# A change to a kernel

A Trainium2 kernel in Tile. Each change is traced through the code before it is run; then its result is given, and at the end why.

## The inputs

From the reference program:

~~~python
kernel_name = 'mk_gnn_preln_d1_gnn_r8_e6f850'
def setup_inputs(seed: int=0):
    np.random.seed(seed)
    _w = jnp.asarray
    def _rec_inputs():
        import jax
        import jax.numpy as jnp
        _gk = jax.random.key(seed)
        x = -0.000202 + 1 * jax.random.normal(jax.random.fold_in(_gk, 1), (12500, 128), jnp.float32)
        _s = jax.random.randint(jax.random.fold_in(_gk, 2), (200000,), 0, 12500, jnp.int32)
        _d = jax.random.randint(jax.random.fold_in(_gk, 3), (200000,), 0, 12500, jnp.int32)
        _loop = jnp.arange(12500, dtype=jnp.int32)
        src = jnp.concatenate([_s, _d, _loop])
        dst = jnp.concatenate([_d, _s, _loop])
        _o = jnp.argsort(dst, stable=True)
        src = src[_o]
        dst = dst[_o]
        edge_attr_20 = -8.62073e-06 + 0.999901 * jax.random.normal(jax.random.fold_in(_gk, 12), (412500, 20), jnp.float32)
        edge_weight = jax.random.uniform(jax.random.fold_in(_gk, 13), (412500,), jnp.float32, 0.0, 0.999999)
        return (x, src, dst, edge_attr_20, edge_weight)
    x, src, dst, edge_attr_20, edge_weight = _rec_inputs()
    def _L0_gnn_setup():
        import jax, jax.numpy as jnp
        import numpy as np
        N_ATOMS = 6250
        N_EDGES = 200000
        N_ATOM_BASIS = 128
        N_RBF = 20
        N_FILTERS = 128
        LOG2 = 0.6931471805599453
        def ssp(x):
            return jax.nn.softplus(x) - LOG2
        key = jax.random.key(seed)
        ks = jax.random.split(key, 16)
        x = jax.random.normal(ks[0], (N_ATOMS, N_ATOM_BASIS), dtype=jnp.float32)
        f_ij = jax.random.normal(ks[1], (N_EDGES, N_RBF), dtype=jnp.float32)
        rcut_ij = jax.random.uniform(ks[2], (N_EDGES,), dtype=jnp.float32)
        idx_i = jnp.sort(jax.random.randint(ks[3], (N_EDGES,), 0, N_ATOMS))
        idx_j = jax.random.randint(ks[4], (N_EDGES,), 0, N_ATOMS)
        s = lambda fi: 1.0 / np.sqrt(fi)
        W_in2f = jax.random.normal(ks[5], (N_ATOM_BASIS, N_FILTERS), dtype=jnp.float32) * s(N_ATOM_BASIS)
        W_f1 = jax.random.normal(ks[6], (N_RBF, N_FILTERS), dtype=jnp.float32) * s(N_RBF)
        b_f1 = jnp.zeros((N_FILTERS,), dtype=jnp.float32)
        W_f2 = jax.random.normal(ks[7], (N_FILTERS, N_FILTERS), dtype=jnp.float32) * s(N_FILTERS)
        b_f2 = jnp.zeros((N_FILTERS,), dtype=jnp.float32)
        W_o1 = jax.random.normal(ks[8], (N_FILTERS, N_ATOM_BASIS), dtype=jnp.float32) * s(N_FILTERS)
        b_o1 = jnp.zeros((N_ATOM_BASIS,), dtype=jnp.float32)
        W_o2 = jax.random.normal(ks[9], (N_ATOM_BASIS, N_ATOM_BASIS), dtype=jnp.float32) * s(N_ATOM_BASIS)
        b_o2 = jnp.zeros((N_ATOM_BASIS,), dtype=jnp.float32)
        return {'x': x, 'f_ij': f_ij, 'rcut_ij': rcut_ij, 'idx_i': idx_i, 'idx_j': idx_j, 'W_in2f': W_in2f, 'W_f1': W_f1, 'b_f1': b_f1, 'W_f2': W_f2, 'b_f2': b_f2, 'W_o1': W_o1, 'b_o1': b_o1, 'W_o2': W_o2, 'b_o2': b_o2}
    _L0_gnn_all = _L0_gnn_setup()
    _L0_gnn_in = {k: v for k, v in _L0_gnn_all.items() if k in ('W_in2f', 'W_f1', 'b_f1', 'W_f2', 'b_f2', 'W_o1', 'b_o1', 'W_o2', 'b_o2')}
    del _L0_gnn_all
    return {'x': x, 'src': src, 'dst': dst, 'edge_attr_20': edge_attr_20, 'edge_weight': edge_weight, 'L0_gnn_W_in2f': _L0_gnn_in['W_in2f'], 'L0_gnn_W_f1': _L0_gnn_in['W_f1'], 'L0_gnn_b_f1': _L0_gnn_in['b_f1'], 'L0_gnn_W_f2': _L0_gnn_in['W_f2'], 'L0_gnn_b_f2': _L0_gnn_in['b_f2'], 'L0_gnn_W_o1': _L0_gnn_in['W_o1'], 'L0_gnn_b_o1': _L0_gnn_in['b_o1'], 'L0_gnn_W_o2': _L0_gnn_in['W_o2'], 'L0_gnn_b_o2': _L0_gnn_in['b_o2']}
~~~

## The kernel

This version passes the check below. Parts that the changes do not touch are left out, as marked.

~~~python
from contextlib import ExitStack
import concourse.bass as bass
import concourse.tile as tile
from concourse import mybir
from concourse.ap import dram_disjoint_views
from concourse.masks import make_identity
from concourse._compat import with_exitstack
F32 = mybir.dt.float32
BF16 = mybir.dt.bfloat16
F16 = mybir.dt.float16
I32 = mybir.dt.int32
AF = mybir.ActivationFunctionType
ALU = mybir.AluOpType
PSUM = bass.MemoryType.PSUM
P = 128
TG = 16
CH = 512
NCHUNK = TG * P // CH
QT = CH // P
SEGS = (105, 36, 30, 19, 8, 4)
XK = 300
RW = P + 1
VIEWS = 16
BG = 8
ZR = 8
ZN = 1
WR = 42
PK = 2
HOLD = 16
WARM = 12
BACK = 8
SBP = 2
SBD = 2
UT = 9
BIG = float(1 << 11)
EPS = 1e-5
FIRST = 64
NEAR = 2 * P
SORT = (tuple(29 + i * 23 // 20 * 4 for i in range(43)) + tuple(range(225, 397, 4))
        + tuple(range(401, 505, 4)))
NS = len(SORT)
GR = 9
GJ = 3
EX = 16
SB3 = 3
MB = 8
EARLY = BACK
LATE = 66
FROM = 430
SW = 107
SF = 44
PRE = 8
def ceil_div(a, b):
    return -(-a // b)
# ... lines 55 to 79 left out
):
    nc = tc.nc
    N, D = x.shape
    NG = f_t.shape[0]
    RBF = w_f1.shape[0]
    FR = RBF * NCHUNK
    NT = NG * TG
    assert D == P and src_t.shape == (P, NT)
    NTILE = ceil_div(N, P)
    SUMT = ceil_div(N + P, P)
    parts = next(n for n in range(3, SUMT + 1) if SUMT % n == 0)
    const = ctx.enter_context(tc.tile_pool(name="const", bufs=1))
    NBLK = NTILE
    NFLAG = 6 * len(SEGS) + 9
    QB = QT * NBLK
    assert sum(SEGS) == NG
    NCH = ceil_div(n_edges, CH)
    LAST = ceil_div(n_edges - (NCH - 1) * CH, P)
    class Segment:
        def __init__(self, k):
            self.g0 = sum(SEGS[:k])
            self.c0 = self.g0 * NCHUNK
            self.c1 = min((self.g0 + SEGS[k]) * NCHUNK, NCH)
            own = [c * CH * N // n_edges for c in (self.c0, self.c1)]
            self.b0 = max(0, own[0] - P // 2) // (P * BG) * BG
# ... lines 105 to 109 left out
            def low(m):
                return max(0, int(m - 5 * m ** 0.5)) // ZR * ZR
            self.low = low(mean)
            self.low_last = low(mean * (N % P or P) / P)
            self.rows = self.row(NBLK)
            self.table = tc.dram_tile([self.rows, RW], F32, name=f"slots{k}")
# ... lines 116 to 118 left out
        def tiles(self, b):
            return self.T + (self.b0 <= b < self.b1)
        def row(self, b):
            return (b * self.T + min(max(b - self.b0, 0), self.b1 - self.b0)) * P
    def sbuf(name, shape, dtype=F32):
        return const.tile(shape, dtype, name=name)
    def spread(t, n):
        return t[:, None, :].to_broadcast([t.shape[0], n, P])
    QN = QT * P
    NQ = ceil_div(N, QN)
    NC = NG * NCHUNK
    NPART = ceil_div(NC, P)
    WP = 3 * WR
# ... lines 132 to 147 left out
    before = sbuf("before", [P, P])
# ... lines 149 to 154 left out
    after = sbuf("after", [P, P], F16)
# ... lines 156 to 179 left out
    ln = ctx.enter_context(tc.tile_pool(name="ln", bufs=2))
    state = ctx.enter_context(tc.tile_pool(name="state", bufs=1))
    early_room = state.tile([P, NTILE * P], F32, name="early_room", tag="agg")
# ... lines 183 to 192 left out
    NP = NC // PK
    heads = [slice(0, FIRST // PK), slice(FIRST // PK, NP)]
    shifts = [sbuf(f"shift{i}", [1, h.stop - h.start], I32) for i, h in enumerate(heads)]
    def early_row(k):
        return early_room[0:1, rows_at + k * NC:rows_at + k * NC + NP]
    first = early_row(0).bitcast(I32)
    base, last_w, strays, kept_in = (early_row(k) for k in range(1, 5))
    def load_x(q, lo=0, hi=QT):
        if q == 0:
            xb = ln.tile([P, QT, P], F32, name="xb")
# ... lines 203 to 205 left out
        n = min(QT, NTILE - q * QT)
        full = min(n, N // P - q * QT)
        xb = ln.tile([P, QT, P], F32, name="xb")
        if full < n:
            nc.vector.memset(xb[:, full:n, :], 0.0)
            nc.sync.dma_start(xb[:N % P, full, :], x[q * QN + full * P:N, :])
        if full:
            nc.sync.dma_start(xb[:, :full, :], x[q * QN:q * QN + full * P, :]
                              .rearrange("(c p) f -> p c f", p=P))
        return xb
    def first_load(i):
        h = heads[i]
        nc.sync.dma_start(first[:, h], dst_c[h.start * PK:h.stop * PK:PK, 0:1]
                          .rearrange("c o -> o c"))
    def runs(i):
        h = heads[i]
        c0 = h.start
        while c0 < h.stop:
            t = table_of[c0 * PK]
            c1 = next((c for c in range(c0, h.stop) if table_of[c * PK] != t), h.stop)
            yield c0, c1, t
            c0 = c1
    def bounds(i, engine):
        for c0, c1, t in runs(i):
            engine.memset(base[:, c0:c1], float(tables[t][0]))
            engine.memset(last_w[:, c0:c1], float(tables[t][1] - WR))
            yield
# ... lines 233 to 249 left out
    def part_load(k):
        c0, n = parts_c[k]
        nc.sync.dma_start(dc[k][:n, :], dst_c[c0:c0 + n, :])
        nc.sync.dma_start(d0_i[k][:n, :], dst_c[c0:c0 + n:PK, 0:1][:, None, :]
                          .to_broadcast([n // PK, PK, 1]))
    def relative(k, engine=nc.vector):
        n = parts_c[k][1]
        d0 = ln.tile([P, 1], F32, name="d0")
        engine.tensor_copy(d0[:n, :], d0_i[k][:n, :])
        if k == 0:
            engine.memset(d0[:SBP, :], 0.0)
        engine.tensor_scalar(rel[:n, k, :], dc[k][:n, :], d0[:n, :], None, op0=ALU.subtract)
    def rel_store(k):
        c0, n = parts_c[k]
        nc.sync.dma_start(rel_d[c0:c0 + n, :], rel[:n, k, :])
    def ranges(psum):
        ends = ln.tile([P, 2, NPART], F32, name="ends", bufs=1)
# ... lines 267 to 278 left out
        worst = ln.tile([P, 1], F32, name="worst_rel", bufs=1)
# ... lines 280 to 283 left out
    def direct(c, n=1):
        nc.sync.dma_start(dst_b[:, c * CH:(c + n) * CH],
                          dst_c[c:c + n, :].rearrange("c e -> (c e)")[None, :]
                          .to_broadcast([P, n * CH]))
# ... lines 288 to 326 left out
        nc.vector.scalar_tensor_tensor(after, ident, BIG, after, op0=ALU.mult, op1=ALU.add)
        nc.vector.tensor_scalar(rest_of, after, -1.0, 1.0, op0=ALU.mult, op1=ALU.add)
    def biases(psum):
        nc.vector.tensor_scalar(nbf1, bf1, -1.0, None, op0=ALU.mult)
        b12 = psum[:, 0, :]
        nc.tensor.matmul(b12, bf1.to_broadcast([P, P]), wf2, start=True, stop=True)
        nc.vector.tensor_add(bf12, b12, bf2)
    def late_loads():
        nc.sync.dma_start(wo1, w_o1)
        nc.sync.dma_start(wo2, w_o2)
        nc.sync.dma_start(bo1, b_o1[:, None])
        nc.sync.dma_start(bo2, b_o2[None, :].to_broadcast([P, P]))
    def late_biases(psum):
        nc.vector.tensor_scalar(nbo1, bo1, -1.0, None, op0=ALU.mult)
        b12 = psum[:, 0, :]
        nc.tensor.matmul(b12, bo1.to_broadcast([P, P]), wo2, start=True, stop=True)
        nc.vector.tensor_add(bo2, b12, bo2)
# ... lines 344 to 346 left out
    def make_h(q, psum, lo=0, hi=QT, hb=None, apart=False):
# ... lines 348 to 354 left out
        st = ln.tile([P, QT, 6], F32, name="st")
        mv = ln.tile([P, QT, 2], F32, name="mv")
# ... lines 357 to 361 left out
        rs = ln.tile([P, QT], F32, name="rs")
# ... lines 363 to 365 left out
        ve = ln.tile([P, QT], F32, name="ve")
        nc.vector.tensor_scalar(ve[:, ts], mv[:, ts, 1], EPS, -0.5, op0=ALU.add, op1=ALU.mult)
        r2 = ln.tile([P, QT], F32, name="r2")
# ... lines 369 to 381 left out
        xT = ln.tile([P, QT, P], F32, name="xT")
# ... lines 383 to 389 left out
        if hb is None:
            hb = ln.tile([P, QT, 3, P], BF16, name="hb")
# ... lines 392 to 417 left out
    def softplus_parts(a, r, z, bias):
        nc.scalar.activation(a, z, AF.Abs, bias=bias)
        nc.scalar.activation(r, z, AF.Relu, bias=bias)
    def softplus_end(a, r):
        softplus_logs(a)
        nc.vector.tensor_add(r, r, a)
    def softplus_logs(a):
        nc.scalar.activation(a, a, AF.Exp, scale=-1.0)
        nc.scalar.activation(a, a, AF.Ln, bias=half, scale=0.5)
    def x_pieces(t0, n):
        n0 = t0 * P
        full = min(n, N // P - t0)
        rest = N - n0 - full * P if full < n else 0
        pieces = []
        if full:
            pieces.append((P, slice(0, full), slice(n0, n0 + full * P)))
        if rest:
            pieces.append((rest, slice(full, n), slice(n0 + full * P, N)))
        return pieces
    def x_load(xo, pieces):
        for p, cs, rows in pieces:
            nc.sync.dma_start(xo[:p, cs, :], x[rows, :].rearrange("(c p) f -> p c f", p=p))
    def x_bias(xo, pieces, engine=nc.vector, b=bo2):
        for p, cs, rows in pieces:
            xi = xo[:p, cs, :]
            engine.tensor_add(xi, xi, spread(b[:p, :], xi.shape[1]))
    def finish(t0, n, sT, quad, psum, z, xo=None, v=None):
        pieces = x_pieces(t0, n)
        if xo is None:
            xo = quad.tile([P, QT, P], F32, name="xo", bufs=6)
# ... lines 448 to 451 left out
        a_n = quad.tile([P, CH], F32, name="a_out", tag="a", bufs=3)[:, :n * P]
        r_n = quad.tile([P, CH], F32, name="r_out", tag="r", bufs=3)[:, :n * P]
# ... lines 454 to 458 left out
        if v is None:
            v = psum.tile([P, QT, P], F32, name="v_out", tag="v", bufs=3)
# ... lines 461 to 470 left out
    def anyway(edge, quad, psum):
        none = edge.tile([P, SUMT // parts * P], F32, name="none", bufs=1)
# ... lines 473 to 476 left out
        with tc.For_i(0, NG, 1) as g:
            f = edge.tile([P, CH], F32, name="f")
# ... lines 479 to 482 left out
            for name, t in (("src", src_t), ("dst", dst_t)):
                e = edge.tile([P, TG], I32, name=name)
                nc.sync.dma_start(e, t[:, bass.ds(g * TG, TG)])
                ends.append(e)
            rcut = edge.tile([P, TG], F32, name="rcut")
            nc.sync.dma_start(rcut, rcut_t[:, bass.ds(g * TG, TG)])
            src = edge.tile([P, TG], F32, name="src_f")
            nc.vector.tensor_copy(src, ends[0])
            a = edge.tile([P, NCHUNK, CH], F32, name="a")
            r = edge.tile([P, NCHUNK, CH], F32, name="r")
            for c in range(NCHUNK):
                z = psum.tile([P, 2, CH], F32, name="z")[:, 0, :]
# ... lines 495 to 498 left out
            count = edge.tile([P, TG], F32, name="count")
            other = edge.tile([P, TG], F32, name="other")
            row = edge.tile([P, TG], I32, name="row")
            for t in range(TG):
                c, i = divmod(t, QT)
                nodes = psum.tile([P, P], F32, name="nodes")
                nc.tensor.transpose(nodes, src[:, t:t + 1].to_broadcast([P, P]), ident)
                same = quad.tile([P, P], F32, name="same")
                nc.vector.tensor_scalar(same, nodes, src[:, t:t + 1], rcut[:, t:t + 1],
                                        op0=ALU.is_equal, op1=ALU.mult)
                mark = quad.tile([P, P], F32, name="mark")
# ... lines 510 to 518 left out
                near = quad.tile([P, 3, P], BF16, name="near")
# ... lines 520 to 522 left out
                v = psum.tile([P, P], F32, name="v", bufs=3)
                nc.tensor.matmul(v, r[:, c, i * P:(i + 1) * P], wf2, start=True, stop=True)
                hg = quad.tile([P, P], F32, name="hg")
                nc.vector.tensor_add(hg, near[:, 1, :], near[:, 2, :])
                nc.vector.tensor_add(hg, hg, near[:, 0, :])
                m = quad.tile([P, P], F32, name="m")
                nc.vector.tensor_add(m, v, bf2)
                nc.vector.tensor_mul(m, m, hg)
                acc = psum.tile([P, P], F32, name="acc")
                nc.tensor.matmul(acc, same, m, start=True, stop=True)
                o = quad.tile([P, P], F32, name="o")
# ... lines 534 to 537 left out
        for t0 in range(0, NTILE, QT):
            n = min(QT, NTILE - t0)
            o = quad.tile([P, QT, P], F32, name="s_out")
            nc.sync.dma_start(o[:, :n, :], sums[t0 * P:(t0 + n) * P, :].rearrange("(c p) f -> p c f", p=P))
            tps = psum.tile([P, QT, P], F32, name="t_out", tag="nodes")
            for i in range(n):
                nc.tensor.transpose(tps[:, i, :], o[:, i, :], ident)
            sT = quad.tile([P, QT, P], F32, name="sT")
            nc.scalar.activation(sT[:, :n, :], tps[:, :n, :], AF.Copy)
            z = psum.tile([P, 2, CH], F32, name="z_out", tag="z")[:, 0, :]
            for _ in finish(t0, n, sT[:, :n, :].rearrange("p c f -> p (c f)"), quad, psum, z):
                pass
    with tc.tile_pool(name="edge", bufs=2) as edge, tc.tile_pool(
        name="quad", bufs=3
    ) as quad, tc.tile_pool(name="state_ps", bufs=1, space=PSUM) as state_ps:
        NB = 2
        SB = 8
        counts = state_ps.tile([P, CH], F32, name="counts")
        free = counts[:, :QB]
        count_ps = counts[:, QB:QB + P // 2].bitcast(BF16)
        z_ps = [state_ps.tile([P, CH], F32, name=f"z{i}") for i in range(2)]
        free_v = free.rearrange("p (b t) -> p t b", t=QT)
        def bank(name):
            return state_ps.tile([P, QT, P], F32, name=name)
# ... lines 562 to 564 left out
        def clear(seg):
            todo = []
            def put(b, e, low):
                half = seg.tiles(b) * P // 2
                v = seg.views[VIEWS][seg.row(b):seg.row(e), :].rearrange(
                    "(r c) f -> r (c f)", c=half)
                for q in range(0, 2 * (e - b), P):
                    n = min(P, 2 * (e - b) - q)
                    for r in range(low, half - low, ZN * ZR):
                        w = min(ZN * ZR, half - low - r)
                        todo.append((
                            v[q:q + n, r * RW:(r + w) * RW].rearrange("r (k f) -> r k f", f=ZR * RW),
                            zero[:n, None, :].to_broadcast([n, w // ZR, ZR * RW])))
            full = (NBLK - 1) // BG * BG
            for b, e in ((0, seg.b0), (seg.b0, min(seg.b1, full)), (seg.b1, full)):
                if b < e:
                    put(b, e, seg.low)
            for b in range(full, NBLK):
                low = seg.low if b < NBLK - 1 else seg.low_last
                half = seg.tiles(b) * P // 2
# ... lines 585 to 591 left out
        def covered(inst, back=0):
            if len(sigs) > back + FREE:
                tc.add_manual_dep(inst.ins, sigs[-1 - back].ins.name,
                                  mybir.DependencyInfo(mybir.DependencyClass.Sync,
                                                       mybir.DependencyReason.DATA),
                                  reason="one signal of TensorE for all of a step")
            return inst
        sigs = []
        def behind(inst, k, i):
            if k - BACK >= 0:
                tc.add_manual_dep(inst.ins, puts[k - BACK][i],
                                  mybir.DependencyInfo(mybir.DependencyClass.Sync,
                                                       mybir.DependencyReason.DATA),
                                  reason="pace of the scatters")
        class Columns:
            def __init__(self, seg, i):
                self.seg = seg
                g = seg.g0 + i * SB
                self.w = w = min(SB, ceil_div(seg.c1, NCHUNK) - g) * TG
                cols = slice(g * TG, g * TG + w)
                self.src_i = edge.tile([P, SB * TG], I32, name="src_i", bufs=3)
                nc.sync.dma_start(self.src_i[:, :w], src_t[:, cols])
                self.rcut = edge.tile([P, SB * TG], F32, name="rcut", bufs=3)
                nc.sync.dma_start(self.rcut[:, :w], rcut_t[:, cols])
                self.work = self.pieces()
            def edges(self):
                w, src_i = self.w, self.src_i
                part = edge.tile([P, SB * TG], I32, name="part")
# ... lines 620 to 622 left out
                self.blk = edge.tile([P, SB * TG], F32, name="blk", bufs=3)
                nc.vector.tensor_copy(self.blk[:, :w], part[:, :w])
                yield
                self.blk16 = edge.tile([P, SB * TG], BF16, name="blk16", bufs=3)
# ... lines 627 to 631 left out
                self.place = edge.tile([P, SB * TG], F32, name="place", bufs=3)
                nc.vector.tensor_copy(self.place[:, :w], src_i[:, :w])
                yield
            def starts(self, engine=nc.vector, lo=0, hi=None):
                seg = self.seg
                hi = hi or self.w
                blk, w = self.blk[:, lo:hi], hi - lo
                row = edge.tile([P, 3, SB * TG], F32, name="row_of", bufs=1)
# ... lines 640 to 655 left out
                if lo == 0:
                    self.start = edge.tile([P, SB * TG], F32, name="start", bufs=3)
# ... lines 658 to 668 left out
            def pieces(self):
                yield from self.edges()
                yield from self.starts()
        all_columns = {}
        later = []
        def columns_of(seg, i):
            key = segs.index(seg), i
            if key not in all_columns:
                all_columns[key] = Columns(seg, i)
            return all_columns[key]
        class Group:
            def __init__(self, g):
                self.g = g
                self.seg = next(s for s in segs if s.g0 * NCHUNK <= g * NCHUNK < s.c1)
                self.n = min(NCHUNK, NCH - g * NCHUNK)
                if g % NB == 0:
                    f = edge.tile([P, NB, CH], F32, name="f")
# ... lines 686 to 694 left out
                self.rel = edge.tile([P, NCHUNK, CH], BF16, name="rel", bufs=4)
# ... lines 696 to 703 left out
            def feed(self, b, queue):
                queue.dma_start(kept["f"][:FR, b, :],
                                f_t[self.g + b].rearrange("j k n -> (j k) n"))
            def near_by(self):
                g, rows = self.g, P if self.g * NCHUNK < SBP else WP
                c0 = SBD if g == 0 else 0
                nc.sync.dma_start(self.rel[:rows, c0:, :],
                                  rel_d[g * NCHUNK + c0:(g + 1) * NCHUNK, :][None, :, :]
                                  .to_broadcast([rows, NCHUNK - c0, CH]))
            def rows(self, c):
# ... lines 714 to 725 left out
                at = k // PK - heads[i].start
                if not kept.get("starts"):
                    top = tables[t][1]
                    n = next((n for n in range(1, HOLD) if at + n == shifts[i].shape[1]
                              or tables[table_of[k + n * PK]][1] != top), HOLD)
                    _, starts = nc.values_load_multi_w_load_instructions(
                        shifts[i][0:1, at:at + n], engines=[mybir.EngineType.SP],
# ... lines 733 to 736 left out
                self.near[c] = edge.tile([WP, P], BF16, name="near", bufs=8)
# ... lines 738 to 740 left out
            def sorted_load(self, c, s):
                t = edge.tile([P, 2 * CH + 4 * QT], BF16, name="sorted", bufs=2)
                nc.sync.dma_start(t[:63, CH:2 * CH], s_rows[s * SW + SF:(s + 1) * SW, :])
                nc.sync.dma_start(t[:WP, :CH], s_rows[s * SW:s * SW + WR, :][:, None, :]
                                  .to_broadcast([WR, 3, CH]))
                cols = t[:, 2 * CH:].bitcast(F32)
                nc.sync.dma_start(cols, s_cols[s * P:(s + 1) * P, :])
                self.sorted[c] = t[:63, CH:2 * CH], t[:WP, :CH], cols
            def col(self, t):
                return t[:, self.at]
            def hidden(self, c, n=2):
                for k in range(c, c + n):
                    if k in self.sorted:
                        for i in range(3):
                            kept["mm"] = nc.tensor.matmul(z_ps[k % 2], wst[:, i, :],
                                                          self.sorted[k][0],
                                                          start=i == 0, stop=i == 2)
                        continue
                    kept["mm"] = nc.tensor.matmul(z_ps[k % 2], wf1z[:FR, k, :], self.f[:FR],
                                                  start=True, stop=True)
            def hidden_log(self, c, n=2):
                for k in range(c, c + n):
                    self.a[k] = quad.tile([P, CH], F32, name="a", bufs=3)
                    nc.scalar.activation(self.a[k], z_ps[k % 2], AF.Abs, bias=bf1)
                    softplus_logs(self.a[k])
            def hidden_end(self, c, n=2):
                for k in range(c, c + n):
                    self.r[k] = quad.tile([P, CH], F32, name="r", bufs=3)
                    nc.vector.scalar_tensor_tensor(self.r[k], z_ps[k % 2], nbf1, self.a.pop(k),
                                                   op0=ALU.max, op1=ALU.add)
            def blocks(self, c):
# ... lines 772 to 775 left out
                inb = quad.tile([P, NBLK, QT], F16, name="inb", bufs=4)
                nc.vector.tensor_tensor(
# ... lines 778 to 780 left out
                    op=ALU.is_equal)
                if self.g * NCHUNK + c == NCH - 1 and LAST < QT:
                    nc.vector.memset(inb[:, :, LAST:], 0.0)
                self.inb[c] = inb.rearrange("p b t -> p (b t)")
            def rank(self, c):
                seg = self.seg
                if c == 0:
                    self.top = edge.tile([P, TG], F32, name="top")
                    self.slot = edge.tile([P, TG], I32, name="slot", bufs=8)
# ... lines 790 to 798 left out
            def rank_end(self, c):
# ... lines 800 to 808 left out
                elif k == seg.cleared - 1 and seg.cleared > seg.c0:
                    later.append(self.cleared_limits(self.used(c)))
                if c == self.n - 1 or self.g < SLOW:
                    w = slice(c * QT if self.g < SLOW else 0, (c + 1) * QT)
                    top = self.top[:, w]
# ... lines 814 to 819 left out
            def pass_on(self):
                nc.tensor.matmul(free, rest_of, kept["inb"], start=False, stop=False,
                                 skip_group_check=True)
            def used(self, c):
                used = state.tile([1, QT, NBLK], F32, name="used")
                nc.vector.scalar_tensor_tensor(
                    used, kept["inb"][0:1, :].rearrange("p (b t) -> p t b", t=QT), 1.0 - BIG,
                    free_v[0:1], op0=ALU.mult, op1=ALU.add)
                return used
            def cleared_limits(self, used):
                seg = self.seg
                self.limit(6 * len(segs), ALU.is_gt, seg.low, used[:, :, :NBLK - 1])
                yield
                self.limit(6 * len(segs) + 1, ALU.is_gt, seg.low_last, used[:, :, NBLK - 1:])
# ... lines 834 to 849 left out
            def limit(self, k, op, bound, used):
                ext = state.tile([1, 1], F32, name="ext")
                nc.vector.tensor_reduce(ext, used, axis=mybir.AxisListType.XY,
                                        op=ALU.max if op == ALU.is_gt else ALU.min)
                nc.vector.tensor_scalar(bad[:, k:k + 1], ext, float(bound), None, op0=op)
            def window(self, c):
                k = self.g * NCHUNK + c
                if k in SORT:
                    self.at_w = self.sorted[c][1]
                    return
                n, of_row = (P, pidx) if k < SBP else (WP, prow)
                rel = dst_b[:, k * CH:(k + 1) * CH] if k < SBD else self.rel[:n, c, :]
                at = quad.tile([P, CH], BF16, name="at")
                nc.vector.tensor_scalar(at[:n, :], rel, of_row[:n, :], None, op0=ALU.is_equal)
                self.at_w = at[:n, :]
            def bias(self, c, at=0):
                v = v_free.pop(at)
                if "parts" in kept:
                    kept["mm"] = nc.tensor.matmul(v, ones_b.to_broadcast([P, P]),
                                                  spread(bias_w, QT), start=True, stop=False,
                                                  skip_group_check=True)
                    return v
                nc.scalar.activation(v, spread(bf12, QT), AF.Copy)
                return v
            def value(self, c, v):
                r = self.r.pop(c)
                k = self.g * NCHUNK + c - 1
                for i in range(QT):
                    mm = nc.tensor.matmul(v[:, i, :], r[:, i * P:(i + 1) * P], wf2,
                                          start=False, stop=True, skip_group_check=True)
                    if i in (1, 2):
                        behind(mm, k, k % 2 + 2 * (i - 1))
                kept["mm"] = mm
                return v
# ... lines 884 to 903 left out
            def picked(self, c, ps):
                hg = quad.tile([P, QT, P], F32, name="hg")
# ... lines 906 to 912 left out
                o = quad.tile([P, QT, RW], F32, name="o", bufs=BACK)
# ... lines 914 to 920 left out
            def message(self, c, v, hg):
                nc.vector.tensor_mul(self.o[c][:, :, :P], v, hg)
            def scatter(self, c, after=None):
# ... lines 924 to 933 left out
                for i in range(LAST if self.g * NCHUNK + c == NCH - 1 else QT):
# ... lines 935 to 942 left out
                    if i == 0 and after is not None:
                        tc.add_manual_dep(
# ... lines 945 to 948 left out
                    if i == 0 and self.g * NCHUNK + c == self.seg.cleared:
                        for name in self.seg.clears:
                            tc.add_manual_dep(
# ... lines 952 to 955 left out
        class Collect:
            def __init__(self, seg, extra=()):
# ... lines 958 to 960 left out
                while b < NBLK:
                    T = seg.tiles(b)
                    n = next(n for n in (4, 2, 1) if n == 1 or n * T <= UT and b % n == 0
                             and b + n <= NBLK and seg.tiles(b + n - 1) == T
                             and not any(i in extra for i in range(b, b + n)))
# ... lines 966 to 972 left out
            def tiles(self, b):
                return self.seg.tiles(b) + (GR if b in self.extra else 0)
            def gathers(self, u):
                b, _, t0, _ = self.units[u]
                return t0 == self.seg.tiles(b)
            def gather(self, u):
                assert "idx" in kept
                m = edge.tile([P, UT, RW], F32, name="m", bufs=MB)
                b = self.units[u][0]
                load = nc.gpsimd.indirect_dma_start(
                    out=m.rearrange("p t f -> p (t f)")[:, :GR * RW], out_offset=None,
                    in_=s_msgs[:, :],
                    in_offset=bass.IndirectOffsetOnAxis(ap=idx[:, b:b + 1], axis=0))
                covered(load, 0)
                self.m[u] = m
            def load(self, u):
                if u >= len(self.units) or self.gathers(u):
                    return
                b, nb, t0, nt = self.units[u]
                T, r = self.seg.tiles(b), self.seg.row(b)
                m = edge.tile([P, UT, RW], F32, name="m", bufs=MB)
# ... lines 994 to 1000 left out
            def compare(self, u, engine=nc.vector):
                _, nb, _, nt = self.units[u]
                n = nb * nt
                to = edge.tile([P, UT, P], F32, name="to", bufs=4)
# ... lines 1005 to 1021 left out
            def add(self, u, j0=0, j1=None):
# ... lines 1023 to 1028 left out
                for j in range(j0, j1):
# ... lines 1030 to 1033 left out
                    kept["mm"] = nc.tensor.matmul(
                        self.acc[b // QT][:, i, :], m[:, j, :P], to[:, j, :],
                        start=t == 0, stop=t == self.tiles(b) - 1)
                    if t == self.tiles(b) - 1 and (i == QT - 1 or b == NBLK - 1):
                        self.done.append(b)
                        owed.append(self)
            def room(self, q):
                kept["turn"] = kept.get("turn", -1) + 1
                if "rest" in kept and kept["turn"] % 3 == 2:
                    return v_ps[0]
                assert "idx" in kept or kept["turn"] % 2 == 0
                return banks[kept["turn"] % (3 if "rest" in kept else 2)]
            def ends(self, u):
                b0, nb, t0, nt = self.units[u]
                b = b0 + nb - 1
                return t0 + nt == self.tiles(b) and (b % QT == QT - 1 or b == NBLK - 1)
            def keep(self):
                for b in self.done:
                    b0 = b // QT * QT
                    acc = self.acc.pop(b // QT)
                    if "agg" not in kept:
                        kept["agg"] = state.tile([P, NBLK, P], F32, name="agg")
                    sums_b = kept["agg"][:, b0:b + 1, :]
                    if self.seg is segs[0]:
                        nc.scalar.activation(sums_b, acc[:, :b + 1 - b0, :], AF.Copy)
                    else:
                        nc.vector.tensor_add(sums_b, sums_b, acc[:, :b + 1 - b0, :])
                self.done = []
        def sorting():
# ... lines 1063 to 1065 left out
            def room(name, ring, n):
                shape = [P, UT, RW] if ring == "m" else [P, UT, P]
                t = edge.tile(shape, F32, name=name, tag=ring, bufs=n)
                return t.rearrange("p t f -> p (t f)")
# ... lines 1070 to 1101 left out
            def load(i):
                s0 = i * SB3
                n = min(SB3, NS - s0)
                if n > 0:
                    nc.sync.dma_start(f_in[i % 2][:, :n * QT, :],
                                      s_f[:, s0 * QT:(s0 + n) * QT, :])
# ... lines 1108 to 1166 left out
            def mark(s):
                nc.vector.tensor_tensor(
                    inb, count_ps[:, None, :nb].to_broadcast([P, QT, nb]),
                    blk[:, s * QT:(s + 1) * QT, None].to_broadcast([P, QT, nb]),
                    op=ALU.is_equal)
            def columns():
                for j in range(QT):
                    nc.tensor.matmul(bank[:, 408 + 2 * j:410 + 2 * j], rows[:SW, j * P:(j + 1) * P],
                                     pick2[:SW, :], start=True, stop=True)
            def columns_end(s):
                nc.scalar.activation(xs, bank[:, 408:408 + 2 * QT], AF.Copy)
                nc.sync.dma_start(s_cols[s * P:(s + 1) * P, :], xs)
            mark(0)
            for s in range(NS):
# ... lines 1181 to 1217 left out
                nc.vector.tensor_scalar(hot[0][:, 0, :], iota, pos[:, 0:1], None, op0=ALU.is_equal)
                if not kept.get("tabled"):
                    yield "end"
                for t in range(1, QT):
# ... lines 1222 to 1238 left out
        def indices():
            nb = NBLK
            bank = banks[1].rearrange("p t f -> p (t f)")
            lo = 10960
            full = state_room[:nb, lo:lo + P]
            ranks = state_room[:nb, lo + P:lo + P + GJ * NS].rearrange("p (j s) -> p j s", s=NS)
            lo += P + GJ * NS
# ... lines 1246 to 1263 left out
            for j in range(2, GJ + 1):
                nc.vector.scalar_tensor_tensor(extra, n_t, float(GR * j), extra,
                                               op0=ALU.is_gt, op1=ALU.add)
            nc.vector.scalar_tensor_tensor(full[:, :NS], places[:nb, :NS], float(CH), start,
                                           op0=ALU.mult, op1=ALU.add)
            yield
            nc.tensor.matmul(r0, extra, tri[:NS, :NS], start=True, stop=True)
            nc.tensor.matmul(total, extra, ones16[:NS, :], start=True, stop=True)
            for j in range(1, GJ + 1):
                nc.vector.tensor_scalar(junk[:, j - 1, :], nall, float(GR * j), None, op0=ALU.is_gt)
                nc.vector.tensor_scalar(values[:, j - 1, :], full[:, :NS], GR * j - dummy, None,
                                        op0=ALU.add)
            yield
# ... lines 1277 to 1283 left out
            nc.tensor.matmul(bank[:1, 484:485], over[:, 0:1], ones[:nb, :], start=True, stop=True)
            nc.vector.memset(full[:, NS:], 0.0)
            yield
            nc.vector.tensor_copy(bad[:, 6 * len(segs) + 2:6 * len(segs) + 3], bank[:1, 484:485])
            for r in range(EX):
                nc.vector.scalar_tensor_tensor(junk, ranks, float(r + 1), values,
                                               op0=ALU.is_equal, op1=ALU.mult,
                                               accum_out=full[:, NS + r:NS + r + 1])
                if r % 3 == 2:
                    yield
            nc.vector.tensor_scalar(full[:, NS:], full[:, NS:], dummy, None, op0=ALU.add)
            yield
            nc.tensor.transpose(bank[:, :nb], full, ident[:nb, :nb])
            nc.vector.tensor_copy(idx, bank[:, :nb])
            kept["idx"] = True
        def presorts():
            yield from sorting()
            yield from indices()
        groups = {}
        NEXT = table_of.index(1) - 1
        LC, PIECES = 20, 2
        LG, LW, LR, LZ, LL, EZ = 12, 6, 6, 4, 3, 2
        DELAY, BEYOND = BACK + 1, 10
        HEAD, SLOW, FREE, RA, RB = 8, 5, 12, 2, 6
        STAGES, ROWS = (1,3,2,0,0,0,1,1,1,1), {2:NEXT,12:NCH}
        def of(k):
            return groups[k // NCHUNK], k % NCHUNK
        hgs, ats, vs, bs = {}, {}, {}, {}
        owed = []
        made = {}
        def part(name, upto, make):
            for j in range(made.get(name, -1) + 1, min(upto, NCH - 1) + 1):
                make(*of(j))
                made[name] = j
        def rows(g, c):
            g.rows(c)
        def blocks(g, c):
            g.blocks(c)
        def hidden(g, c):
            assert made.get("end", -1) >= g.g * NCHUNK + c - 2
            g.hidden(c, 1)
        def hidden_log(g, c):
            g.hidden_log(c, 1)
        def hidden_end(g, c):
            g.hidden_end(c, 1)
        def window(g, c):
            g.window(c)
            ats[g.g * NCHUNK + c] = g.at_w
        def group(j):
            if j not in groups and j < NG:
                groups[j] = Group(j)
        def ranks(j):
            if 0 <= j < NCH and j not in SORT:
                g, c = of(j)
                g.rank(c)
                yield
                g.rank_end(c)
        tops, ps = [], {}
        waiting = []
        LAG, PACED = 1, 24
        def ahead(k):
            return k + min(LR, RA + max(k, 0) // RB)
        ORDER, FIRST_ORDER = "TMHPRXEBCKSAVUZWJL", "MTBHVPWENISLJZRU"
        LATE_ORDER, LATER = "EMTBCKHAVSPIWJZRLU", 430
        def step(k, units=(), order=None):
            def has(j):
                return 0 <= j < NCH
            def message(j):
                if j in vs:
                    g, c = of(j)
                    g.message(c, vs[j], hgs.pop(j))
                    v_free.append(vs.pop(j))
                    waiting.append(j)
                    scatter()
            def scatter():
                while waiting:
                    j = waiting[0]
                    paced = PACED <= j and k < NCH - PACED // 2
                    if paced and j > k - LAG:
                        return
                    g, c = of(waiting.pop(0))
                    g.scatter(c, sigs[-1] if paced else None)
            def keep():
                for c in owed:
                    c.keep()
                owed.clear()
            def tops_of():
                for r in tops:
                    for _ in r:
                        pass
                tops.clear()
            def midway():
                if kept.get("want") == "mid":
                    kept["want"] = next(before_all, "mid")
            def compares():
                for c, u in units:
                    c.compare(u)
            def scaled():
                if k + 1 in ps:
                    g, c = of(k + 1)
                    hgs[k + 1] = g.picked(c, ps[k + 1])
                    v_free.append(ps.pop(k + 1))
            def valued():
                if k + 1 in bs:
                    g, c = of(k + 1)
                    vs[k + 1] = g.value(c, bs.pop(k + 1))
            def summed():
                for c, u, j0, j1 in jobs.get(k, ()):
                    c.add(u, j0, j1)
            def picked():
                if has(k + 2) and k + 2 in ats:
                    g, c = of(k + 2)
                    ps[k + 2] = v_free.pop(0)
                    g.pick(c, ats.pop(k + 2), ps[k + 2])
            def biased():
                if has(k + 2) and k + 2 not in bs and k + 2 not in vs:
                    g, c = of(k + 2)
                    bs[k + 2] = g.bias(c)
            def biased_next():
                if has(k + 1) and k + 1 not in bs and k + 1 not in vs:
                    g, c = of(k + 1)
                    bs[k + 1] = g.bias(c, 0 if "parts" in kept else -1)
            def columns():
                for _ in range(PIECES if k > 2 else 3):
                    while later and next(later[0], "end") == "end":
                        later.pop(0)
            def ranked():
                upto = max(made["rank"], ahead(k))
                ready = [ranks(j) for j in range(made["rank"] + 1, upto + 1)]
                made["rank"] = upto
                for r in ready[:-1]:
                    for _ in r:
                        pass
                for r in ready[-1:]:
                    next(r, None)
                    tops.append(r)
            def signal():
                sigs.append(kept["mm"])
            if order == "M":
                return message(k)
            for d in (2, 0):
                if k + d >= LC - NCHUNK and (k + d) % NCHUNK == 0 and k + d + LC < NCH:
                    g = (k + d + LC) // NCHUNK
                    seg = next(s for s in segs if g < s.g0 + SEGS[segs.index(s)])
                    if (g - seg.g0) % SB == 0:
                        cols = columns_of(seg, (g - seg.g0) // SB)
                        if d == 0:
                            later.append(cols.work)
            for j in range(max(groups) + 1, min(k + LG, 2 * k + 8) // NCHUNK + 1):
                group(j)
            part("rows", min(k + LW, kept.get("rows", NCH)), rows)
            for c, u in units:
                c.load(u + AHEAD)
            for c, u in due_gathers.get(k, ()):
                c.gather(u)
            parts = {
                "E": lambda: part("end", min(k + EZ, made["log"]), hidden_end),
                "M": lambda: message(k),
                "N": lambda: message(k + 1),
                "T": tops_of,
                "X": midway,
                "B": lambda: part("blocks", ahead(k + 1), blocks),
                "C": compares,
                "K": keep,
                "H": scaled,
                "V": valued,
                "S": summed,
                "P": picked,
                "I": biased,
                "A": biased_next,
                "W": lambda: part("window", k + 3, window),
                "J": columns,
                "Z": lambda: part("hidden", min(k + LZ, made["end"] + 2), hidden),
                "R": ranked,
                "L": lambda: part("log", min(k + LL, made["hidden"]), hidden_log),
                "U": signal,
            }
            if k == LATER:
                assert "idx" in kept
                del kept["parts"]
            for p in order or (FIRST_ORDER if k < HEAD else ORDER if k < LATER else LATE_ORDER):
                parts[p]()
        zeros = {}
        units = {}
        jobs = {}
        collects = []
        share = [sum(seg.tiles(b) for b in range(NBLK)) for seg in segs[:-3]]
        extras = [[] for _ in segs]
        for b in range(NBLK):
            i = max((i for i in range(len(share)) if i or b >= LATE),
                    key=lambda i: share[i] * (b + 1) / sum(share) - len(extras[i]))
            extras[i].append(b)
        collects = [Collect(seg, e) for seg, e in zip(segs, extras)]
        AHEAD = 3
        clears = [(seg, d) for seg in segs for d in clear(seg)]
        due = [seg.cleared - 20 if seg is segs[0] else seg.c0 - 10 for seg in segs]
        todo = [sum(seg is s for s, _ in clears) for seg in segs]
        t0, i = 8, 0
        while i < len(segs):
            j = max(range(i, len(segs)), key=lambda j: sum(todo[i:j + 1]) / (due[j] - t0))
            n = sum(todo[i:j + 1])
            for m in range(n):
                zeros.setdefault(t0 + m * (due[j] - t0) // n, []).append(clears.pop(0))
            t0, i = due[j], j + 1
        at = [min(max(seg.c1 + DELAY, FROM), NCH) for seg in segs[:-1]]
        work = [sum(c.tiles(b) for b in range(NBLK)) for c in collects[:-1]]
        end = NCH + BEYOND
        share = [0.5 if k < SORT[-1] else 1.0 if k < NCH else 1.6 for k in range(end + 200)]
        upto = [sum(share[:k]) for k in range(end + 200)]
        at, end = [upto[k] for k in at], upto[end]
        rate = {}
        while len(rate) < len(at):
            n = len(at) - len(rate)
            j = max(range(n), key=lambda j: sum(work[j:n]) / (end - at[j]))
            for i in range(j, n):
                rate[i] = sum(work[j:n]) / (end - at[j])
            end = at[j]
        pos, k = 0.0, 0
        jobs = {}
        for i, c in enumerate(collects[:-1]):
            for u, (_, nb, _, nt) in enumerate(c.units):
                n = nb * nt
                for j in range(n):
                    pos = max(pos, at[i])
                    k = max(k, next(k for k in range(FROM, len(upto)) if upto[k] > pos))
                    work_k = jobs.setdefault(k, [])
                    if work_k and work_k[-1][:2] == (c, u):
                        work_k[-1] = c, u, work_k[-1][2], j + 1
                    else:
                        work_k.append((c, u, j, j + 1))
                    if j == 0:
                        units.setdefault(k - 1, []).append((c, u))
                    pos += 1 / rate[i]
                if c.ends(u):
                    k += 1
        for k in range(min(units), max(jobs) + 1):
            jobs.setdefault(k, [])
            units.setdefault(k, [])
        due_gathers = {}
        for k in sorted(units):
            for c, u in units[k]:
                if c.gathers(u):
                    due_gathers.setdefault(max(k - EARLY, SORT[-1] + 4), []).append((c, u))
        def x_ahead(homes, engine, b):
            pending = []
            for q, xo in homes:
                n = min(QT, NTILE - q * QT)
                pieces = x_pieces(q * QT, n)
                x_load(xo, pieces)
                xs[q] = xo
                pending.append((xo, pieces))
                yield
                yield
                if len(pending) > 2:
                    x_bias(*pending.pop(0), engine, b)
            for w in pending:
                yield
                x_bias(*w, engine, b)
        def as_quad(t):
            return t.rearrange("p (c f) -> p c f", f=P)
        xs = {}
        NX, NOW = 6, 5
        def early_homes():
            for q in range(NX):
                if q < 4:
                    yield q, ln.tile([P, QT, P], F32, name="xo", tag=("xb", "xT")[q // 2],
                                     bufs=2)
                else:
                    t = ln.tile([P, QT, 3, P], BF16, name="xo", tag="hb", bufs=2)
                    yield q, as_quad(t.rearrange("p c k f -> p (c k f)")[:, :2 * CH].bitcast(F32))
        def late_homes():
            for q in range(NX, NX + 12, 2):
                if q < NX + 8:
                    t = edge.tile([P, NCHUNK, CH], BF16, name="xr", tag="rel", bufs=4)
                    t = t.rearrange("p c e -> p (c e)").bitcast(F32)
                else:
                    t = edge.tile([P, NB, CH], F32, name="xf", tag="f")
# ... lines 1561 to 1563 left out
            for q in range(NX + 12, NX + 14):
                yield q, quad.tile([P, QT, P], F32, name="xh", tag="hg")
            for q in range(NX + 14, NQ):
                t = quad.tile([P, QT, RW], F32, name="xm", tag="o", bufs=BACK)
                yield q, t[:, :, :P]
        def bias_parts():
            t, w = hb0[:, 0, 2, :], ln.tile([P, QT, P], F32, name="xT")[:, 0, :]
# ... lines 1571 to 1600 left out
        def side():
            others = rest()
            for i in range(1000):
                if i % 9 == 0 and 2 + i // 9 < NQ:
                    quads.append(make_h(2 + i // 9, banks[0], apart=i > 0))
                for m in list(quads):
                    if next(m, 1):
                        quads.remove(m)
                if i >= 5 and next(others, 1) and not quads and 2 + i // 9 >= NQ:
                    kept["tabled"] = True
                    return
                yield
        with tc.manual_schedule():
# ... lines 1614 to 1689 left out
            before_all = presorts()
            for k in range(0, max(NCH, max(units) + 1)):
                for seg, d in zeros.get(k, ()):
                    seg.clears.append(nc.sync.dma_start(*d).ins.name)
                now = units.get(k, ())
                for c, u in now:
                    if u == 0:
                        for i in range(AHEAD):
                            c.load(i)
                if k == NCH:
                    kept["rest"] = True
                step(k, now)
# ... lines 1702 to 1712 left out
                if k > NEXT - 3:
                    next(aside, None)
                if k >= PRE and kept.get("want") != "mid":
                    kept["want"] = next(before_all, "mid")
                if k >= XK:
# ... lines 1718 to 1721 left out
            worst = state.tile([1, 1], F32, name="worst")
# ... lines 1723 to 1740 left out
            def stages(q):
                for d in (1, 2, 3, 4, 5):
                    if 0 <= q - d < NQ:
                        next(outs[q - d], None)
            def x_next(u):
                for w in x_due.pop(u - 3, ()):
                    x_bias(*w, nc.gpsimd, bo2)
                if u % 3 < 2 and NOW < len(late):
                    w = late.pop(NOW)
                    x_load(*w)
                    x_due[u] = [w]
# ... lines 1752 to 1781 left out
    with tc.If(missed > 0):
        with tc.tile_pool(name="any_e", bufs=2) as edge, tc.tile_pool(
            name="any_q", bufs=2
        ) as quad, tc.tile_pool(name="any_ps", bufs=1, space=PSUM) as psum:
            anyway(edge, quad, psum)
_WEIGHTS = ["W_in2f", "W_f1", "b_f1", "W_f2", "b_f2", "W_o1", "b_o1", "W_o2", "b_o2"]
def kernel(**inputs):
# ... lines 1789 to 1796 left out
    def padded(a, spread=0):
        more = np.arange(pad, dtype=a.dtype) * spread % x.shape[0]
        return np.concatenate([np.asarray(a), more.astype(a.dtype)])
    def by_partition(a):
        return np.ascontiguousarray(a.reshape(-1, P).T)
# ... lines 1802 to 1805 left out
    def chosen(a):
        a = a.reshape(-1, QT, P, *a.shape[1:])[chunks]
        return np.ascontiguousarray(np.moveaxis(a, 2, 0).reshape(P, NS * QT, *a.shape[3:]))
# ... lines 1809 to 1826 left out
    args = [
        nc.dram_tensor(f"in_{k}", a.shape, mybir.dt.from_np(a.dtype), kind="ExternalInput").ap()
        for k, a in arrays.items()
    ]
    args.append(nc.dram_tensor("out_0", x.shape, F32, kind="ExternalOutput").ap())
# ... lines 1832 to 1836 left out
~~~

## The check

Each version is built for the chip and then run in the instruction-level simulator with its race detector on. The run must end, and the outputs must be finite and agree with the reference within bounds. A version can fail by a data race, a semaphore race, a deadlock, NaN or inf, wrong values, a read of memory that it has not written, or a refusal by the build. The simulator fills memory that was never written with NaN and refuses most reads of bytes that still belong to an earlier tile. Tile gives a tile its slot at its first write; tiles of one tag take their slots in the order in which the code first writes them, while other ready work may be reordered; a deadlock over slots is found when the kernel is built.

## Change 1, to the kernel above

~~~diff
--- before.py
+++ after.py
@@ -1499,7 +1499,7 @@
                 rate[i] = sum(work[j:n]) / (end - at[j])
             end = at[j]
         pos, k = 0.0, 0
-        jobs = {}
+        jobs, full = {}, {}
         for i, c in enumerate(collects[:-1]):
             for u, (_, nb, _, nt) in enumerate(c.units):
                 n = nb * nt
@@ -1515,7 +1515,8 @@
                         units.setdefault(k - 1, []).append((c, u))
                     pos += 1 / rate[i]
                 if c.ends(u):
-                    k += 1
+                    full[k] = full.get(k, 0) + 1
+                    k += k < NCH or full[k] > 1
         for k in range(min(units), max(jobs) + 1):
             jobs.setdefault(k, [])
             units.setdefault(k, [])
~~~

### Trace

1. The diff, in order.
   - `jobs, full = {}, {}` adds a Python counter of quads that end in each step.
   - `k += k < NCH or full[k] > 1` still advances after every end while k < NCH. From NCH on it advances only after the second end of a step. This moves entries of `jobs` and `units`, and through them the order of `compare` (tag "to", 4 slots), `load` (tag "m", 8 slots), `add` (PSUM banks from `room`) and `keep`.

2. Sizes. NCH = ceil(412500/512) = 806. NBLK = ceil(12500/128) = 98, so each collect has 25 quads, the last with two blocks. Segment 4 covers chunks 760 to 792. About 16384·128/12500 ≈ 168 messages fall in one block, which suggests T = 2, and 3 inside b0..b1. The line that sets T is left out. b0 = (11791−64)//1024·8 = 88.

3. Which quads run after NCH? `at` is 430, 573, 693, 769, 801. The work estimate gives a rate near 12 tiles per share unit, and `end` lies 10 steps of 1.6 behind NCH. That leaves about 190 tiles, so the tail is almost all of segment 4's roughly 200 tiles.

4. Units per quad. With T = 2, n = 4 gives 8 ≤ UT = 9, hence one unit. From block 88 on, 4·3 = 12 > 9, so n = 2 and two units per quad. Quads 0 to 21 have one unit each, 22 and 23 have two, and 24 has one or two depending on b1, which is left out.

5. Is the tail held by the cap or by `pos`? Two quads of 8 tiles use 16/12 ≈ 1.35 share units against 1.6 per step. Thus k gains on `pos`, and the cap of two quads governs by the end.

6. Does `keep` tolerate two ends in a step? `self.done` receives both b, `owed` receives self twice, and the second `keep` finds an empty list. `self.acc` is keyed by b // QT. The bookkeeping closes.

7. Banks. After `kept["rest"]`, turns use banks[0], banks[1], v_ps[0] in a cycle of three. If quads t−2 and t−1 end in step k−1, both are kept in step k. There, quad t reuses the bank of t−3, kept earlier, and quad t+1 reuses the bank of t−2, whose `keep` stands in step k itself. Text order K before S makes the values right.

8. What of the switch from modulo 2 to modulo 3 at NCH? A quad begun in banks[1] at an odd turn T with T % 3 == 0 is followed by banks[1] again. If it ends in step NCH, the next quad may now start there before its `keep`. Whether the turn count falls so depends on sizes left out; this remains a possible wrong value.

9. The "to" ring. LATE_ORDER runs C before K before S. In step k, `compare` writes the tiles of step k+1 while those of step k are not yet read by `add`. One-unit quads: 2 + 2 = 4, exactly `bufs=4`. Does the region of two-unit quads also fit?
   - Pairing (20,21), (22,23): step k has 2 tiles live and writes 4. The third write needs quad 20's tile back, the fourth needs quad 21's.
   - Pairing (21,22), (23,24): 3 are live and at least 3 are written. The second write needs quad 21's tile, the third needs the first tile of quad 22.
   Either way some compare must wait for an `add` of the second quad in step k.

10. Can that add run? By step 7 the second quad writes the bank of t−2, so TensorE waits for `nc.vector.tensor_add(sums_b, sums_b, acc...)` in `keep`. `compare` has `engine=nc.vector`, and K follows C inside `tc.manual_schedule()`. The Trainium skill's PSUM page states that VectorE's queue is strict FIFO. So the compare waits for the add, the add for the keep, and the keep stands behind the compare.

11. Did the earlier schedule meet this? One quad per step gives at most 2 + 2 = 4 tiles in segment 4, so no compare there needs a tile of the current step. The constant 4 agrees with that.

12. The "m" ring: `AHEAD = 3` on top of 2 + 4 live units makes 9 against MB = 8. A load then waits for an add of the first quad, which can run; this is no cycle by itself.

13. Weighing: step 10 is a cycle over slots, fixed by the emitted order and met while building. The aliasing of step 8 is only possible and would show later. The uncertainty lies in T and in the hidden bodies of `compare` and `add`. The expected result is a deadlock over the "to" slots near the last quads of segment 4.

Verdict before the run: it deadlocks (chance of passing: 17 in 100).

### Result

The version deadlocked.

~~~text
DeadlockException: Deadlock detected!
Tile to_49968 (needed by I-49969, InstTensorTensor from kernel.py::1013) is waiting for a slot of tag 'to' (without tag= or offset=, a tile's tag is its name) of pool 'edge' (bufs=4); all of that tag's slots are held by to_49938, to_49962, to_49964, to_49966.
If the tiles on a line above must be live at the same time, raise bufs= for their tag or give some of them another tag.
  line 1833, in kernel: with tile.TileContext(nc) as tc:
~~~

## Trying a fix

Steps 9 and 10 found this fault. to_49962, to_49964 and to_49966 fit the first three writes for quads 22 and 23, to_49968 the fourth; to_49938 is likely quad 21's tile. A repair can emit `keep` before `compare` in the packed steps.

~~~diff
--- before.py
+++ after.py
@@ -1700,5 +1700,5 @@
                 if k == NCH:
                     kept["rest"] = True
-                step(k, now)
+                step(k, now, LATE_ORDER.replace("CK", "KC") if k >= NCH else None)
                 if k == max(units):
                     for i in range(AHEAD):
~~~

From NCH on, the bank of quad 19 is emptied before the compares, so quad 21's add can run and return the slot; two quads per step stay. At most four compares per step need only tiles whose adds no longer depend on later VectorE work. No space is added. Risks are the left-out handover to the last collect, the "m" ring with its 8 slots, and the bank switch at NCH. These look smaller than the cured fault. Chance of passing: 77 in 100.

The patched version passed the check.

The pass confirms that `keep` ahead of `compare` removes the deadlock; the patched version was not run on a chip. It cures the fault for the check and keeps both quads per step. From NCH on, compares can no longer start ahead of `keep`. The forecast's "the bank of quad 19" is wrong: by the cycle of three, quad 21 reuses quad 18's bank. The handover in left-out lines was a guess.

## Why change 1 failed

The deciding rule is order on one engine: a VectorE write that waits for a slot holds back every VectorE instruction emitted after it. It rests on the code's `tc.manual_schedule()` and the strict FIFO that the Trainium skill's PSUM page gives. Before the change, `k += 1` after each end kept two quads out of one step, so in segment 4 four "to" slots covered the live tiles and the new ones.

On a chip. The build stops while the instructions are being ordered, so no program exists and nothing reaches a chip.

The trace in hindsight. The verdict was right. Steps 7, 9 and 10 decided it; the first pairing of step 9 matches one older holder and three new ones. Step 5 is slightly off: "16/12 ≈ 1.35" is 1.33; the conclusion stands. Step 12 is false: "makes 9 against MB = 8". `if u >= len(self.units)` stops loading, and quad 24 has at most two units, so the count is 2 + 4 + 2 = 8 at most, which fits. Steps 4 and 9 rest on T and b1, left out; the message supports the result, not those values. Step 8's doubt about the change to three banks is not a fault in this run: the patched version keeps the placement of the quads and `room`, and passed.

To carry over. When a schedule change lets more units finish per step, recount the live tiles of each ring. For a slot that must come back within the step, follow its reader to the bank it needs and check that the evacuation of that bank is not emitted behind the waiting write on the same engine.
